# A change to a kernel

A Trainium2 kernel in raw Bass. Each change is traced through the code before it is run; then its result is given, and at the end why.

## The kernel

This version passes the check below. Parts that the changes do not touch are left out, as marked.

~~~python
from contextlib import ExitStack
import concourse.bass as bass
from concourse import mybir
F32 = mybir.dt.float32
F16 = mybir.dt.float16
BF16 = mybir.dt.bfloat16
U16 = mybir.dt.uint16
U32 = mybir.dt.uint32
ALU = mybir.AluOpType
ACT = mybir.ActivationFunctionType
AX = mybir.AxisListType
P = 128
FP8_MAX = 448.0
FP8_LEAST = 2.0 ** -6
AMAX_LEAST = 1e-12
LN_EPS = 1e-5
KEEP4 = 2.0 ** 20
EXPONENT = 0x7F800000
EXPONENT16 = 0x7F80
HALF16 = 0x0040
WEIGHT_TOP = 2.0 ** 14
WEIGHT_LEAST = 2.0 ** -100
Z_DOWN = 2.0 ** -9
def gated_block(nc, x_in, ctx_in, mask_in, g_xattn, g_ffn, U_in, V_in, W1_in, b1_in, W2_in, b2_in, out):
    B, S, D = x_in.shape
    K, _, R = U_in.shape
    KR = K * R
    T = S // P
    C = D // P
    E = KR // P
    assert T == C == E == 4 and D == KR == 512 and ctx_in.shape[1] == D
    W = T * D
    HW = W // 2
    with ExitStack() as stack:
        def sb(name, shape, dt=F32):
            return stack.enter_context(nc.sbuf_tensor(name, shape, dt))
        def sem(name):
            return stack.enter_context(nc.semaphore(name))
        x = sb("x", [P, B * T, D])
        xn = sb("xn", [P, B, W])
        cx = sb("cx", [P, B, W])
        xq = sb("xq", [P, T, D], F16)
        cq = sb("cq", [P, C, D], F16)
        xqT = sb("xqT", [P, C, S], F16)
        magic = sb("magic", [P, 2, W], BF16)
        shifted = sb("shifted", [P, 2, HW])
# ... lines 47 to 53 left out
        W1_hi, W1_lo = sb("W1_hi", [P, C, D], F16), sb("W1_lo", [P, C, D], F16)
        VT_hi, VT_lo = sb("VT_hi", [P, C, KR], F16), sb("VT_lo", [P, C, KR], F16)
        UT_hi, UT_lo = sb("UT_hi", [P, E, D], F16), sb("UT_lo", [P, E, D], F16)
        W1_raw, V_raw, VT32 = hT[:, :, :], z[:, :, :], z[:, :, :]
        U_raw = zT[:, :, :, :].rearrange("p a e s -> p (a e s)").bitcast(F32).rearrange("p (c q) -> p c q", q=KR)
        U_raw4 = U_raw.rearrange("p c (k r) -> p c k r", r=R)
        UT32 = xn[:, 0, :].rearrange("p (e d) -> p e d", d=D)
        tmask = sb("tmask", [P, B, D])
# ... lines 62 to 65 left out
        tgates = sb("tgates", [P, 2])
        ident = sb("ident", [P, P])
        ident16 = sb("ident16", [P, P], F16)
        ones = sb("ones", [3, P])
# ... lines 70 to 75 left out
        rstd = sb("rstd", [P, B + 1, T])
        nmr = sb("nmr", [P, B + 1, T])
        wsum = sb("wsum", [P, 3])
        wtop = sb("wtop", [3, 1])
        wdiag = sb("wdiag", [3, 3])
        wpow = sb("wpow", [P, 3])
        wup = sb("wup", [P, 3])
        wdown = sb("wdown", [P, 3])
        amax = sb("amax", [P, 2, B])
        amax2 = sb("amax2", [P, 2])
        atop = sb("atop", [2, 1])
        adiag = sb("adiag", [2, 2])
        aall = sb("aall", [P, 2])
        qrec = sb("qrec", [P, 2])
        qscale = sb("qscale", [P, 2])
        qscale20 = sb("qscale20", [P, 2])
# ... lines 92 to 94 left out
        top = sb("top", [P, T])
# ... lines 96 to 100 left out
        prod = [stack.enter_context(nc.psum_tensor(f"prod{t}", [P, 512], F32)) for t in range(4)]
        turn = [stack.enter_context(nc.psum_tensor(f"turn{n}", [P, 512], F32)) for n in range(3)]
        logits = stack.enter_context(nc.psum_tensor("logits", [P, 512], F32))
        top_turned, top_all = logits[:, 0:P], logits[:, P:2 * P]
        def turn_x(t):
            return turn[t % 3][:, :].bitcast(F16)[:, 0:D].rearrange("p (c s) -> p c s", s=P)
        def turn_z(t):
            return turn[(T + t) % 3][:, :].rearrange("p (c s) -> p c s", s=P)
        def turn_y(t):
            return turn[(2 * T + t) % 3][:, :].rearrange("p (c s) -> p c s", s=P)
        x_loaded = [sem(f"x_loaded{b}") for b in range(B)]
        ctx_loaded = [sem(f"ctx_loaded{b}") for b in range(B)]
        w_loaded = [sem(f"w_loaded{n}") for n in range(3)]
        small_loaded = sem("small_loaded")
        mask_loaded = sem("mask_loaded")
        out_stored = sem("out_stored")
        consts_ready = sem("consts_ready")
        ones_laid = sem("ones_laid")
        gates_ready = sem("gates_ready")
        w_summed = sem("w_summed")
        wtop_turned = sem("wtop_turned")
        wdiag_ready = sem("wdiag_ready")
        wall_ready = sem("wall_ready")
        wscale_ready = sem("wscale_ready")
        v_turned = sem("v_turned")
        v_out = sem("v_out")
        u_turned = sem("u_turned")
        u_out = sem("u_out")
        w_hi_ready = sem("w_hi_ready")
        w_lo_ready = sem("w_lo_ready")
        var_ready = sem("var_ready")
        root_ready = sem("root_ready")
        ln_ready = sem("ln_ready")
        xn_ready = sem("xn_ready")
        amax_ready = sem("amax_ready")
        atop_turned = sem("atop_turned")
        adiag_ready = sem("adiag_ready")
        aall_ready = sem("aall_ready")
        mask_added = sem("mask_added")
        tmask_ready = sem("tmask_ready")
        qscale_ready = sem("qscale_ready")
        x_scaled = sem("x_scaled")
        ctx_scaled = sem("ctx_scaled")
        xq_ready = sem("xq_ready")
        cq_ready = sem("cq_ready")
        xq_turned = sem("xq_turned")
        xqT_ready = sem("xqT_ready")
        attn_ready = sem("attn_ready")
        x1_ready = sem("x1_ready")
        y_ready = sem("y_ready")
        y_turned = sem("y_turned")
        y_hi_ready = sem("y_hi_ready")
        y_lo_ready = sem("y_lo_ready")
# ... lines 154 to 168 left out
        def _(sp):
            def load_x(b):
                sp.dma_start(x[:, b * T:(b + 1) * T, :],
                             x_in[b].rearrange("(t p) d -> p t d", p=P)).then_inc(x_loaded[b], 16)
            def load_ctx(b):
                sp.dma_start(cx[:, b, :].rearrange("p (c n) -> p c n", n=D),
                             ctx_in[b].rearrange("(c p) n -> p c n", p=P)).then_inc(ctx_loaded[b], 16)
            for b in range(B):
                load_x(b)
                load_ctx(b)
            sp.dma_start(W1_raw, W1_in.rearrange("(c p) e -> p c e", p=P)).then_inc(w_loaded[0], 16)
            sp.dma_start(V_raw, V_in.rearrange("k r d -> (k r) d").rearrange("(e p) d -> p e d", p=P))\
              .then_inc(w_loaded[1], 16)
            sp.dma_start(tmask[:, :, :].rearrange("p b d -> p (b d)"),
                         mask_in.rearrange("b o d -> o (b d)").to_broadcast([P, B * D])).then_inc(mask_loaded, 16)
            for c in range(C):
                sp.dma_start(U_raw4[:, c], U_in[:, c * P:(c + 1) * P, :].rearrange("k p r -> p k r"))\
                  .then_inc(w_loaded[2], 16)
            for b in range(B):
                for t in range(T):
                    sp.wait_ge(result_ready, T * b + t + 1)
                    sp.dma_start(out[b, t * P:(t + 1) * P, :], x[:, b * T + t, :]).then_inc(out_stored, 16)
            sp.wait_ge(out_stored, 16 * B * T)
        @block.gpsimd
        def _(pool):
            for m in (ident, ident16):
                nc.gpsimd.memset(m[:, :], 0.0).then_inc(ones_laid, 1)
            nc.gpsimd.memset(ones[:, :], 1.0)
            nc.gpsimd.memset(minus_half[:, :], -0.5)
# ... lines 198 to 202 left out
            def inverse_root(n, slot):
                pool.wait_ge(var_ready, n + 1)
                nc.gpsimd.tensor_tensor(root[:, slot, :], ve[:, slot, :], minus_half[:, :], ALU.pow)\
                  .then_inc(root_ready, 1)
            def add_mask(b):
                pool.wait_ge(xn_ready, b + 1)
                for t in range(T):
                    xt = x[:, b * T + t, :]
                    nc.gpsimd.tensor_tensor(xt, xt, tmask[:, b, :], ALU.add).then_inc(mask_added, 1)
            for b in range(B):
                inverse_root(b, b)
            pool.wait_ge(gates_ready, 1)
            pool.wait_ge(mask_loaded, 16)
            nc.gpsimd.tensor_scalar(tmask[:, :, :], tmask[:, :, :], tgates[:, 0:1], 1.0, ALU.mult, ALU.mult)\
              .then_inc(tmask_ready, 1)
            pool.wait_ge(tmask_ready, 1)
            add_mask(0)
            inverse_root(B, B)
            for b in range(1, B):
                add_mask(b)
                inverse_root(B + b, B)
        @block.scalar
        def _(act):
            act.dma_start(gates[:, 0:1], g_xattn.unsqueeze(0).to_broadcast([P, 1])).then_inc(small_loaded, 16)
            act.dma_start(gates[:, 1:2], g_ffn.unsqueeze(0).to_broadcast([P, 1])).then_inc(small_loaded, 16)
            act.dma_start(b2[:, :], b2_in.unsqueeze(0).to_broadcast([P, K])).then_inc(small_loaded, 16)
            act.dma_start(b1[:, :], b1_in.rearrange("(c p) -> p c", p=P),
                          allow_slow_non_contiguous=True).then_inc(small_loaded, 16)
            act.dma_start(W2[:, :, :], W2_in.rearrange("(c p) k -> p c k", p=P)).then_inc(small_loaded, 16)
            def norm_x(b):
                act.wait_ge(ln_ready, b + 1)
                for t in range(T):
                    last = nc.scalar.activation(xn[:, b, t * D:(t + 1) * D], x[:, b * T + t, :], ACT.Identity,
                                                bias=nmr[:, b, t:t + 1], scale=rstd[:, b, t:t + 1])
                last.then_inc(xn_ready, 1)
            def sum_abs(n, raw, junk):
                nc.scalar.activation(junk.bitcast(BF16), raw, ACT.Abs, accum_out=wsum[:, n:n + 1])\
                  .then_inc(w_summed, 1)
            def hi_part(n, hi, raw):
                act.wait_ge(w_summed, n + 1)
                nc.scalar.activation(hi[:, :, :], raw, ACT.Copy, scale=wup[:, n:n + 1]).then_inc(w_hi_ready, 1)
            def scale_half(b, which, h):
                if b:
                    act.wait_ge((xq_ready, cq_ready)[which], 2 * b)
                src = (xn, cx)[which][:, b, h * HW:(h + 1) * HW]
                nc.scalar.activation(magic[:, which, h * HW:(h + 1) * HW], src, ACT.Copy,
                                     scale=qscale20[:, which:which + 1])\
                  .then_inc((x_scaled, ctx_scaled)[which], 1)
                nc.scalar.activation(src, src, ACT.Copy, scale=qscale[:, which:which + 1])\
                  .then_inc((x_scaled, ctx_scaled)[which], 1)
            def turn_out_x(b, tiles=range(T)):
                for t in tiles:
                    act.wait_ge(xq_turned, T * b + t + 1)
                    nc.scalar.activation(xqT[:, :, t * P:(t + 1) * P], turn_x(t), ACT.Copy).then_inc(xqT_ready, 1)
            def norm_x1(b):
                act.wait_ge(ln_ready, B + b + 1)
                for t in range(T + 2):
                    if t < T:
                        nc.scalar.activation(y[:, t, :], x[:, b * T + t, :], ACT.Identity,
                                             bias=nmr[:, B, t:t + 1], scale=rstd[:, B, t:t + 1]).then_inc(y_ready, 1)
                    if t >= 2:
                        act.wait_ge(y_turned, T * b + t - 1)
                        nc.scalar.activation(yT_hi[:, :, (t - 2) * P:(t - 1) * P], turn_y(t - 2), ACT.Copy)\
                          .then_inc(y_hi_ready, 1)
            def relu_h(b, chunks):
                for c in chunks:
                    act.wait_ge(h_ready, C * b + c + 1)
                    nc.scalar.activation(hT[:, c, :], prod[c][:, :], ACT.Relu,
                                         bias=b1[:, c:c + 1], scale=wdown[:, 0:1]).then_inc(relu_ready, 1)
            def exp_low(b):
                act.wait_ge(low_ready, b + 1)
                nc.scalar.activation(ex[:, :, :], low[:, :, :], ACT.Exp).then_inc(ex_ready, 1)
            def hi_z(b):
                for t in range(T):
                    act.wait_ge(z_turned, T * b + t + 1)
                    nc.scalar.activation(zT_hi[:, :, t * P:(t + 1) * P], turn_z(t), ACT.Copy)\
                      .then_inc(z_hi_ready, 1)
            for b in range(B):
                norm_x(b)
            act.wait_ge(small_loaded, 5 * 16)
            nc.scalar.activation(tgates[:, :], gates[:, :], ACT.Tanh).then_inc(gates_ready, 1)
            act.wait_ge(w_loaded[0], 16)
            sum_abs(0, W1_raw, W1_hi[:, :, :])
            act.wait_ge(w_loaded[1], 16)
            sum_abs(1, V_raw, VT_hi[:, :, :])
            act.wait_ge(qscale_ready, 2)
            for which in (1, 0):
                for h in range(2):
                    scale_half(0, which, h)
            act.wait_ge(v_turned, C)
            act.wait_ge(w_summed, 2)
            for c in range(C):
                last = nc.scalar.activation(VT32[:, c, :], prod[c][:, :], ACT.Copy)
            last.then_inc(v_out, 1)
            act.wait_ge(w_loaded[2], 16 * C)
            sum_abs(2, U_raw, UT_hi[:, :, :])
            turn_out_x(0, (0, 1))
            turn_out_x(0, (2, 3))
            act.wait_ge(wscale_ready, 1)
            hi_part(0, W1_hi, W1_raw)
            act.wait_ge(xq_ready, 2)
            for e in range(E):
                act.wait_ge(u_turned, e + 1)
                nc.scalar.activation(UT32[:, e, :], prod[e][:, :], ACT.Copy).then_inc(u_out, 1)
            norm_x1(0)
            act.wait_ge(v_out, 1)
# ... lines 309 to 332 left out
        def _(dve):
            v = nc.vector
            done = [0]
            def link(ins):
                done[0] += 1
                ins.then_inc(dve_done, 1)
            def join(but=0):
                dve.wait_ge(dve_done, done[0] - but)
            def lo_part(n, lo, raw, hi):
                dve.wait_ge(w_hi_ready, n + 1)
                v.scalar_tensor_tensor(lo[:, :, :], raw, wup[:, n:n + 1], hi[:, :, :], ALU.mult, ALU.subtract)\
                 .then_inc(w_lo_ready, 1)
            def over_partitions(n, top, diag, turned, ready):
                dve.wait_ge(turned, 1)
                link(v.tensor_reduce(top[:, :], top_turned[0:n, :], AX.X, ALU.max))
                join()
                v.tensor_scalar(diag[:, :], ident[0:n, 0:n], top[:, :], None, ALU.mult).then_inc(ready, 1)
            def moments(b, slot):
                for t in range(T):
                    link(v.bn_stats(bn[:, t, :], x[:, b * T + t, :]))
                moments_end(slot)
            def moments_end(slot):
                for t in range(T):
                    join(T - 1)
                    link(v.bn_aggr(mv[:, slot, t, :], bn[:, t, :]))
                join()
                v.tensor_scalar(ve[:, slot, :], mv[:, slot, :, 1], LN_EPS, None, ALU.add).then_inc(var_ready, 1)
            def norms(n, slot):
                dve.wait_ge(root_ready, n + 1)
                dve.wait_ge(var_ready, n + 1)
                link(v.tensor_tensor(newt[:, :], root[:, slot, :], root[:, slot, :], ALU.mult))
                join()
                link(v.tensor_tensor(newt[:, :], newt[:, :], ve[:, slot, :], ALU.mult))
                join()
                link(v.tensor_scalar(newt[:, :], newt[:, :], -0.5, 1.5, ALU.mult, ALU.add))
                join()
                link(v.tensor_tensor(rstd[:, slot, :], root[:, slot, :], newt[:, :], ALU.mult))
                join()
                v.scalar_tensor_tensor(nmr[:, slot, :], mv[:, slot, :, 0], -1.0, rstd[:, slot, :],
                                       ALU.mult, ALU.mult).then_inc(ln_ready, 1)
            def x_max(b):
                dve.wait_ge(xn_ready, b + 1)
                link(v.tensor_reduce(amax[:, 0, b:b + 1], xn[:, b, :], AX.X, ALU.max, apply_absolute_value=True))
            def ctx_max(b):
                dve.wait_ge(ctx_loaded[b], 16)
                link(v.tensor_reduce(amax[:, 1, b:b + 1], cx[:, b, :], AX.X, ALU.max, apply_absolute_value=True))
            def quantise(dst, src, which, halves, scaled, count, ready):
                k = len(halves)
                part = [slice(h * HW, (h + 1) * HW) for h in halves]
                m = [magic[:, which, p] for p in part]
                for i in range(k):
                    dve.wait_ge(scaled, count + 2 * halves[i] + 1)
                    link(v.tensor_scalar(m[i].bitcast(U16), m[i].bitcast(U16), EXPONENT16, HALF16,
                                         ALU.bitwise_and, ALU.bitwise_or))
                least = 1.5 * FP8_LEAST * KEEP4
                for i in range(k):
                    join(k - 1)
                    dve.wait_ge(scaled, count + 2 * halves[i] + 2)
                    link(v.scalar_tensor_tensor(shifted[:, halves[i], :], m[i], least, src[:, part[i]],
                                                ALU.max, ALU.add))
                for i in range(k):
                    join(k - 1)
                    link(v.scalar_tensor_tensor(dst[:, part[i]], m[i], least, shifted[:, halves[i], :],
                                                ALU.max, ALU.subtract))
                for i in range(k):
                    join(k - 1 - i)
                    v.tensor_scalar(dst[:, part[i]], dst[:, part[i]], FP8_MAX, -FP8_MAX, ALU.min, ALU.max)\
                     .then_inc(ready, 1)
            xq2 = xq[:, :, :].rearrange("p t d -> p (t d)")
            cq2 = cq[:, :, :].rearrange("p c n -> p (c n)")
            def quantise_x(b, halves=(0, 1)):
                dve.wait_ge(xq_turned, T * b)
                quantise(xq2, xn[:, b, :], 0, halves, x_scaled, 4 * b, xq_ready)
            def quantise_ctx(b, halves=(0, 1)):
                dve.wait_ge(attn_ready, T * b)
                quantise(cq2, cx[:, b, :], 1, halves, ctx_scaled, 4 * b, cq_ready)
            def add_attn(b, t):
                dve.wait_ge(attn_ready, T * b + t + 1)
                dve.wait_ge(mask_added, T * b + t + 1)
                xt = x[:, b * T + t, :]
                v.scalar_tensor_tensor(xt, prod[t][:, :], undo_a[:, :], xt, ALU.mult, ALU.add)\
                 .then_inc(x1_ready, 1)
                dve.wait_ge(x1_ready, T * b + t + 1)
                link(v.bn_stats(bn[:, t, :], xt))
            def lo_y(b, t):
                dve.wait_ge(y_hi_ready, T * b + t + 1)
                here = slice(t * P, (t + 1) * P)
                v.tensor_tensor(yT_lo[:, :, here], turn_y(t), yT_hi[:, :, here], ALU.subtract)\
                 .then_inc(y_lo_ready, 1)
            def softmax_down(b):
                dve.wait_ge(logits_ready, b + 1)
                lg = logits[:, 0:T * K].rearrange("p (t k) -> p t k", k=K)
                link(v.tensor_tensor(logit[:, :, :], lg, b2[:, :].unsqueeze(1).to_broadcast([P, T, K]), ALU.add))
                join()
                link(v.tensor_reduce(top[:, :], logit[:, :, :], AX.X, ALU.max))
                join()
                v.tensor_tensor(low[:, :, :], logit[:, :, :], top[:, :].unsqueeze(2).to_broadcast([P, T, K]),
                                ALU.subtract).then_inc(low_ready, 1)
            def softmax_up(b):
                dve.wait_ge(ex_ready, b + 1)
                link(v.tensor_reduce(tot[:, :], ex[:, :, :], AX.X, ALU.add))
                join()
                link(v.reciprocal(rtot[:, :], tot[:, :]))
                join()
                link(v.tensor_tensor(alpha[:, :, :], ex[:, :, :], rtot[:, :].unsqueeze(2).to_broadcast([P, T, K]),
                                     ALU.mult))
                join()
            def weigh(b, t):
                dve.wait_ge(vy_ready, T * b + t + 1)
                if t == 0:
                    dve.wait_ge(z_turned, T * b)
                v.scalar_tensor_tensor(z[:, t, :].rearrange("p (k r) -> p k r", r=R),
                                       prod[t][:, :].rearrange("p (k r) -> p k r", r=R), Z_DOWN,
                                       alpha[:, t, :].unsqueeze(2).to_broadcast([P, K, R]),
                                       ALU.mult, ALU.mult).then_inc(z_ready, 1)
            def lo_z(b, t):
                dve.wait_ge(z_hi_ready, T * b + t + 1)
                here = slice(t * P, (t + 1) * P)
                v.tensor_tensor(zT_lo[:, :, here], turn_z(t), zT_hi[:, :, here], ALU.subtract)\
                 .then_inc(z_lo_ready, 1)
            def add_ffn(b, t):
                dve.wait_ge(o_ready, T * b + t + 1)
                xt = x[:, b * T + t, :]
                v.scalar_tensor_tensor(xt, prod[t][:, :], undo_o[:, :], xt, ALU.mult, ALU.add)\
                 .then_inc(result_ready, 1)
            for b in range(B):
                dve.wait_ge(x_loaded[b], 16)
                moments(b, b)
                if b:
                    x_max(b - 1)
                ctx_max(b)
                norms(b, b)
            x_max(B - 1)
            join()
            v.tensor_reduce(amax2[:, :], amax[:, :, :], AX.X, ALU.max).then_inc(amax_ready, 1)
            dve.wait_ge(consts_ready, 2)
            over_partitions(2, atop, adiag, atop_turned, adiag_ready)
            dve.wait_ge(aall_ready, 1)
            link(v.tensor_scalar(aall[:, :], top_all[:, 0:2], AMAX_LEAST, None, ALU.max))
            join()
            link(v.reciprocal(qrec[:, :], aall[:, :]))
            join()
            v.tensor_scalar(qscale20[:, :], qrec[:, :], -FP8_MAX, KEEP4, ALU.mult, ALU.mult).then_inc(qscale_ready, 1)
            v.tensor_scalar(qscale[:, :], qrec[:, :], -FP8_MAX, None, ALU.mult).then_inc(qscale_ready, 1)
            link(v.tensor_scalar(aall[:, :], aall[:, :], 1.0 / FP8_MAX, None, ALU.mult))
            dve.wait_ge(gates_ready, 1)
            join()
            link(v.tensor_tensor(undo_a[:, :], aall[:, 0:1], aall[:, 1:2], ALU.mult))
            join()
            link(v.tensor_tensor(undo_a[:, :], undo_a[:, :], tgates[:, 0:1], ALU.mult))
            quantise_ctx(0, (0,))
            quantise_ctx(0, (1,))
            quantise_x(0, (0,))
            over_partitions(3, wtop, wdiag, wtop_turned, wdiag_ready)
            quantise_x(0, (1,))
            dve.wait_ge(wall_ready, 1)
            link(v.tensor_scalar(wpow[:, :], top_all[:, 0:3], WEIGHT_LEAST, None, ALU.max))
            join()
            link(v.tensor_scalar(wpow[:, :].bitcast(U32), wpow[:, :].bitcast(U32), EXPONENT, None, ALU.bitwise_and))
            join()
            link(v.reciprocal(wup[:, :], wpow[:, :]))
            link(v.tensor_scalar(wdown[:, :], wpow[:, :], 1.0 / WEIGHT_TOP, None, ALU.mult))
            join()
            v.tensor_scalar(wup[:, :], wup[:, :], WEIGHT_TOP, None, ALU.mult).then_inc(wscale_ready, 1)
            add_attn(0, 0)
            add_attn(0, 1)
# ... lines 499 to 503 left out
            link(v.tensor_tensor(undo_o[:, :], undo_o[:, :], tgates[:, 1:2], ALU.mult))
            dve.wait_ge(wscale_ready, 1)
            norms(B, B)
            lo_part(0, W1_lo, W1_raw, W1_hi)
            for t in range(T):
                lo_y(0, t)
            lo_part(1, VT_lo, VT32, VT_hi)
            lo_part(2, UT_lo, UT32, UT_hi)
            for b in range(B):
                ahead = b + 1 < B
                if ahead:
# ... lines 515 to 534 left out
                    add_attn(b + 1, 3)
                    moments_end(B)
                    norms(B + b + 1, B)
                add_ffn(b, 0)
                add_ffn(b, 1)
                add_ffn(b, 2)
                if ahead:
# ... lines 542 to 545 left out
        def _(pe):
            mm, transpose = nc.tensor.matmul, nc.tensor.transpose
            def turn_tile(dst, src, eye):
                for c in range(4):
                    last = transpose(dst[:, c, :], src[:, c * P:(c + 1) * P], eye)
                return last
# ... lines 552 to 559 left out
                    last = mm(dst, a_lo(c), m_hi(c), start=False, stop=(c == 3))
                    next(between, None)
                return last
            def spread(src, n, top, diag, turned, wanted, ready, meanwhile=None):
                transpose(top_turned[0:n, :], src, ident[:, :]).then_inc(turned, 1)
                if meanwhile:
                    meanwhile()
                pe.wait_ge(wanted, 1)
                mm(top_all[:, 0:n], ones[0:n, :], diag[:, :], start=True, stop=True).then_inc(ready, 1)
            pe.wait_ge(consts_ready, 2)
            pe.wait_ge(w_loaded[1], 16)
            for c in range(C):
                for e in range(E):
                    last = transpose(prod[c][:, e * P:(e + 1) * P], V_raw[:, e, c * P:(c + 1) * P], ident[:, :])
                last.then_inc(v_turned, 1)
            pe.wait_ge(amax_ready, 1)
            spread(amax2[:, :], 2, atop, adiag, atop_turned, adiag_ready, aall_ready)
            def turn_xq(b, tiles=range(T)):
                for t in tiles:
                    pe.wait_ge(xq_ready, 2 * b + t // 2 + 1)
                    if t == 3:
                        pe.wait_ge(xqT_ready, T * b + 1)
                    elif b:
                        pe.wait_ge(y_lo_ready, T * (b - 1) + t + 2)
                    turn_tile(turn_x(t), xq[:, t, :], ident16[:, :]).then_inc(xq_turned, 1)
            def attend(b, t):
                if t == 0:
                    pe.wait_ge(cq_ready, 2 * b + 2)
                if b:
                    pe.wait_ge(z_ready, T * (b - 1) + t + 1)
                pe.wait_ge(xqT_ready, T * b + t + 1)
                for c in range(C):
                    last = mm(prod[t][:, :], xqT[:, c, t * P:(t + 1) * P], cq[:, c, :],
                              start=(c == 0), stop=(c == C - 1))
                last.then_inc(attn_ready, 1)
            def turn_y1(b, t):
                pe.wait_ge(y_ready, T * b + t + 1)
                if t == 3:
                    pe.wait_ge(y_lo_ready, T * b + 1)
                elif b:
                    pe.wait_ge(z_lo_ready, T * (b - 1) + t + 2)
                turn_tile(turn_y(t), y[:, t, :], ident[:, :]).then_inc(y_turned, 1)
            def hidden(b):
                pe.wait_ge(y_lo_ready, T * b + T)
                for e in range(C):
                    if b:
                        pe.wait_ge(result_ready, T * (b - 1) + e + 1)
                    cols = slice(e * P, (e + 1) * P)
                    three_pass(prod[e][:, :], lambda c: W1_hi[:, c, cols], lambda c: W1_lo[:, c, cols],
                               lambda c: yT_hi[:, c, :], lambda c: yT_lo[:, c, :]).then_inc(h_ready, 1)
            def v_products(b, t, between=()):
                rows = slice(t * P, (t + 1) * P)
                three_pass(prod[t][:, :], lambda c: yT_hi[:, c, rows], lambda c: yT_lo[:, c, rows],
                           lambda c: VT_hi[:, c, :], lambda c: VT_lo[:, c, :], between).then_inc(vy_ready, 1)
            def logit_products(b):
                for t in range(T):
                    for c in range(C):
                        last = mm(logits[:, t * K:(t + 1) * K], hT[:, c, t * P:(t + 1) * P], W2[:, c, :],
                                  start=(c == 0), stop=(c == C - 1))
                        if (t, c) == (T - 1, C - 1):
                            last.then_inc(logits_ready, 1)
                        if c % 2:
                            yield
            def turn_z1(b, t, ahead):
                pe.wait_ge(z_ready, T * b + t + 1)
                if t == 3:
                    pe.wait_ge(z_lo_ready, T * b + 1)
                elif ahead:
                    pe.wait_ge(xqT_ready, T * (b + 1) + t + 2)
                turn_tile(turn_z(t), z[:, t, :], ident[:, :]).then_inc(z_turned, 1)
            def o_products(b, t, ahead):
                pe.wait_ge(z_lo_ready, T * b + t + 1)
                if ahead:
                    pe.wait_ge(x1_ready, T * (b + 1) + t + 1)
                rows = slice(t * P, (t + 1) * P)
                three_pass(prod[t][:, :], lambda c: zT_hi[:, c, rows], lambda c: zT_lo[:, c, rows],
                           lambda c: UT_hi[:, c, :], lambda c: UT_lo[:, c, :]).then_inc(o_ready, 1)
            pe.wait_ge(v_out, 1)
            pe.wait_ge(w_summed, 3)
            pe.wait_ge(qscale_ready, 1)
            spread(wsum[:, :], 3, wtop, wdiag, wtop_turned, wdiag_ready, wall_ready, lambda: turn_xq(0, (0, 1)))
            attend(0, 0)
            attend(0, 1)
            turn_xq(0, (2, 3))
# ... lines 644 to 689 left out
_INS = ["x", "ctx_2048", "mask_Bx1xS2_ff0", "g_xattn", "g_ffn", "L0_ffn_U", "L0_ffn_V", "L0_ffn_W1", "L0_ffn_b1",
        "L0_ffn_W2", "L0_ffn_b2"]
def kernel(**inputs):
# ... lines 693 to 697 left out
    for name in _INS:
        a = np.ascontiguousarray(inputs[name])
        arrays[f"in_{name}"] = a
        args.append(nc.dram_tensor(f"in_{name}", a.shape, mybir.dt.from_np(a.dtype), kind="ExternalInput").ap())
    out = nc.dram_tensor("out", arrays["in_x"].shape, F32, kind="ExternalOutput").ap()
# ... lines 703 to 706 left out
~~~

## The check

Each version is built for the chip and then run in the instruction-level simulator with its race detector on. The run must end, and the outputs must be finite and agree with the reference within bounds. A version can fail by a data race, a semaphore race, a deadlock, NaN or inf, wrong values, a read of memory that it has not written, or a refusal by the build. The simulator fills memory that was never written with NaN and refuses most reads of bytes that still belong to an earlier tile.

## Change 1, to the kernel above

~~~diff
--- before.py
+++ after.py
@@ -17,6 +17,7 @@
 KEEP4 = 2.0 ** 20
 EXPONENT = 0x7F800000
 EXPONENT16 = 0x7F80
+LEAST16 = 1.5 * FP8_LEAST * KEEP4
 HALF16 = 0x0040
 WEIGHT_TOP = 2.0 ** 14
 WEIGHT_LEAST = 2.0 ** -100
@@ -54,6 +55,8 @@
         W1_hi, W1_lo = sb("W1_hi", [P, C, D], F16), sb("W1_lo", [P, C, D], F16)
         VT_hi, VT_lo = sb("VT_hi", [P, C, KR], F16), sb("VT_lo", [P, C, KR], F16)
         UT_hi, UT_lo = sb("UT_hi", [P, E, D], F16), sb("UT_lo", [P, E, D], F16)
+        xq2 = xq[:, :, :].rearrange("p t d -> p (t d)")
+        cq2 = cq[:, :, :].rearrange("p c n -> p (c n)")
         W1_raw, V_raw, VT32 = hT[:, :, :], z[:, :, :], z[:, :, :]
         U_raw = zT[:, :, :, :].rearrange("p a e s -> p (a e s)").bitcast(F32).rearrange("p (c q) -> p c q", q=KR)
         U_raw4 = U_raw.rearrange("p c (k r) -> p c k r", r=R)
@@ -83,8 +86,7 @@
         wdown = sb("wdown", [P, 3])
         amax = sb("amax", [P, 2, B])
         amax2 = sb("amax2", [P, 2])
-        atop = sb("atop", [2, 1])
-        adiag = sb("adiag", [2, 2])
+        atop = [sb("atop_x", [1, 1]), sb("atop_ctx", [1, 1])]
         aall = sb("aall", [P, 2])
         qrec = sb("qrec", [P, 2])
         qscale = sb("qscale", [P, 2])
@@ -101,17 +103,20 @@
         prod = [stack.enter_context(nc.psum_tensor(f"prod{t}", [P, 512], F32)) for t in range(4)]
         turn = [stack.enter_context(nc.psum_tensor(f"turn{n}", [P, 512], F32)) for n in range(3)]
         logits = stack.enter_context(nc.psum_tensor("logits", [P, 512], F32))
-        top_turned, top_all = logits[:, 0:P], logits[:, P:2 * P]
+        turned_at, all_at = [slice(n * P, (n + 1) * P) for n in range(3)], [slice(384, 385), slice(385, 386),
+                                                                            slice(386, 389)]
         def turn_x(t):
             return turn[t % 3][:, :].bitcast(F16)[:, 0:D].rearrange("p (c s) -> p c s", s=P)
         def turn_z(t):
             return turn[(T + t) % 3][:, :].rearrange("p (c s) -> p c s", s=P)
         def turn_y(t):
             return turn[(2 * T + t) % 3][:, :].rearrange("p (c s) -> p c s", s=P)
+        x_begun = sem("x_begun")
         x_loaded = [sem(f"x_loaded{b}") for b in range(B)]
         ctx_loaded = [sem(f"ctx_loaded{b}") for b in range(B)]
         w_loaded = [sem(f"w_loaded{n}") for n in range(3)]
         small_loaded = sem("small_loaded")
+        mask_begun = sem("mask_begun")
         mask_loaded = sem("mask_loaded")
         out_stored = sem("out_stored")
         consts_ready = sem("consts_ready")
@@ -126,28 +131,32 @@
         v_out = sem("v_out")
         u_turned = sem("u_turned")
         u_out = sem("u_out")
+        w_scaled = sem("w_scaled")
         w_hi_ready = sem("w_hi_ready")
         w_lo_ready = sem("w_lo_ready")
         var_ready = sem("var_ready")
         root_ready = sem("root_ready")
         ln_ready = sem("ln_ready")
         xn_ready = sem("xn_ready")
-        amax_ready = sem("amax_ready")
-        atop_turned = sem("atop_turned")
-        adiag_ready = sem("adiag_ready")
-        aall_ready = sem("aall_ready")
+        amax_ready = [sem("amax_x_ready"), sem("amax_ctx_ready")]
+        atop_turned = [sem("atop_x_turned"), sem("atop_ctx_turned")]
+        atop_ready = [sem("atop_x_ready"), sem("atop_ctx_ready")]
+        aall_ready = [sem("aall_x_ready"), sem("aall_ctx_ready")]
         mask_added = sem("mask_added")
         tmask_ready = sem("tmask_ready")
-        qscale_ready = sem("qscale_ready")
+        qscale_ready = [sem("qscale_x_ready"), sem("qscale_ctx_ready")]
         x_scaled = sem("x_scaled")
         ctx_scaled = sem("ctx_scaled")
+        shifted_ready = sem("shifted_ready")
+        grid_ready = sem("grid_ready")
         xq_ready = sem("xq_ready")
         cq_ready = sem("cq_ready")
         xq_turned = sem("xq_turned")
         xqT_ready = sem("xqT_ready")
         attn_ready = sem("attn_ready")
         x1_ready = sem("x1_ready")
-        y_ready = sem("y_ready")
+        y_even_ready = sem("y_even_ready")
+        y_odd_ready = sem("y_odd_ready")
         y_turned = sem("y_turned")
         y_hi_ready = sem("y_hi_ready")
         y_lo_ready = sem("y_lo_ready")
@@ -173,17 +182,23 @@
             def load_ctx(b):
                 sp.dma_start(cx[:, b, :].rearrange("p (c n) -> p c n", n=D),
                              ctx_in[b].rearrange("(c p) n -> p c n", p=P)).then_inc(ctx_loaded[b], 16)
-            for b in range(B):
+            for t in range(0, T, 2):
+                sp.dma_start(x[:, t:t + 2, :], x_in[0, t * P:(t + 2) * P, :].rearrange("(t p) d -> p t d", p=P))\
+                  .then_inc(x_loaded[0] if t else x_begun, 16)
+            for b in range(1, B):
                 load_x(b)
-                load_ctx(b)
+                load_ctx(b - 1)
+            load_ctx(B - 1)
+            sp.dma_start(tmask[:, 0, :], mask_in[0].to_broadcast([P, D])).then_inc(mask_begun, 16)
             sp.dma_start(W1_raw, W1_in.rearrange("(c p) e -> p c e", p=P)).then_inc(w_loaded[0], 16)
             sp.dma_start(V_raw, V_in.rearrange("k r d -> (k r) d").rearrange("(e p) d -> p e d", p=P))\
               .then_inc(w_loaded[1], 16)
-            sp.dma_start(tmask[:, :, :].rearrange("p b d -> p (b d)"),
-                         mask_in.rearrange("b o d -> o (b d)").to_broadcast([P, B * D])).then_inc(mask_loaded, 16)
             for c in range(C):
                 sp.dma_start(U_raw4[:, c], U_in[:, c * P:(c + 1) * P, :].rearrange("k p r -> p k r"))\
                   .then_inc(w_loaded[2], 16)
+            sp.dma_start(tmask[:, 1:, :].rearrange("p b d -> p (b d)"),
+                         mask_in[1:].rearrange("b o d -> o (b d)").to_broadcast([P, (B - 1) * D]))\
+              .then_inc(mask_loaded, 16)
             for b in range(B):
                 for t in range(T):
                     sp.wait_ge(result_ready, T * b + t + 1)
@@ -209,15 +224,37 @@
                 for t in range(T):
                     xt = x[:, b * T + t, :]
                     nc.gpsimd.tensor_tensor(xt, xt, tmask[:, b, :], ALU.add).then_inc(mask_added, 1)
+            def grid(n, part, which, dst):
+                pool.wait_ge(shifted_ready, n + 1)
+                nc.gpsimd.tensor_tensor(dst[:, part], magic[:, which, part], shifted[:, n % 2, :], ALU.subtract)\
+                  .then_inc(grid_ready, 1)
+            def lo_part(n, lo, raw, hi):
+                pool.wait_ge(w_hi_ready, n + 1)
+                nc.gpsimd.tensor_scalar(raw, raw, wup[:, n:n + 1], 1.0, ALU.mult, ALU.mult).then_inc(w_scaled, 1)
+                pool.wait_ge(w_scaled, n + 1)
+                nc.gpsimd.tensor_tensor(lo[:, :, :], raw, hi[:, :, :], ALU.subtract).then_inc(w_lo_ready, 1)
+            def scale_mask(b):
+                nc.gpsimd.tensor_scalar(tmask[:, b, :], tmask[:, b, :], tgates[:, 0:1], 1.0, ALU.mult, ALU.mult)\
+                  .then_inc(tmask_ready, 1)
             for b in range(B):
                 inverse_root(b, b)
             pool.wait_ge(gates_ready, 1)
-            pool.wait_ge(mask_loaded, 16)
-            nc.gpsimd.tensor_scalar(tmask[:, :, :], tmask[:, :, :], tgates[:, 0:1], 1.0, ALU.mult, ALU.mult)\
-              .then_inc(tmask_ready, 1)
+            pool.wait_ge(mask_begun, 16)
+            scale_mask(0)
             pool.wait_ge(tmask_ready, 1)
             add_mask(0)
+            halves = [slice(0, HW), slice(HW, W)]
+            grid(0, halves[0], 1, cq2)
+            grid(1, halves[1], 1, cq2)
+            grid(2, halves[1], 0, xq2)
+            lo_part(0, W1_lo, W1_raw, W1_hi)
             inverse_root(B, B)
+            lo_part(1, VT_lo, VT32, VT_hi)
+            lo_part(2, UT_lo, UT32, UT_hi)
+            pool.wait_ge(mask_loaded, 16)
+            for b in range(1, B):
+                scale_mask(b)
+            pool.wait_ge(tmask_ready, B)
             for b in range(1, B):
                 add_mask(b)
                 inverse_root(B + b, B)
@@ -257,9 +294,9 @@
             def norm_x1(b):
                 act.wait_ge(ln_ready, B + b + 1)
                 for t in range(T + 2):
-                    if t < T:
+                    if t < T and t % 2 == 0:
                         nc.scalar.activation(y[:, t, :], x[:, b * T + t, :], ACT.Identity,
-                                             bias=nmr[:, B, t:t + 1], scale=rstd[:, B, t:t + 1]).then_inc(y_ready, 1)
+                                             bias=nmr[:, B, t:t + 1], scale=rstd[:, B, t:t + 1]).then_inc(y_even_ready, 1)
                     if t >= 2:
                         act.wait_ge(y_turned, T * b + t - 1)
                         nc.scalar.activation(yT_hi[:, :, (t - 2) * P:(t - 1) * P], turn_y(t - 2), ACT.Copy)\
@@ -277,25 +314,29 @@
                     act.wait_ge(z_turned, T * b + t + 1)
                     nc.scalar.activation(zT_hi[:, :, t * P:(t + 1) * P], turn_z(t), ACT.Copy)\
                       .then_inc(z_hi_ready, 1)
-            for b in range(B):
-                norm_x(b)
+            norm_x(0)
+            norm_x(1)
             act.wait_ge(small_loaded, 5 * 16)
             nc.scalar.activation(tgates[:, :], gates[:, :], ACT.Tanh).then_inc(gates_ready, 1)
+            norm_x(2)
+            norm_x(3)
             act.wait_ge(w_loaded[0], 16)
             sum_abs(0, W1_raw, W1_hi[:, :, :])
             act.wait_ge(w_loaded[1], 16)
             sum_abs(1, V_raw, VT_hi[:, :, :])
-            act.wait_ge(qscale_ready, 2)
-            for which in (1, 0):
-                for h in range(2):
-                    scale_half(0, which, h)
+            act.wait_ge(qscale_ready[1], 2)
+            scale_half(0, 1, 0)
+            scale_half(0, 1, 1)
+            act.wait_ge(qscale_ready[0], 2)
+            scale_half(0, 0, 1)
+            scale_half(0, 0, 0)
+            act.wait_ge(w_loaded[2], 16 * C)
+            sum_abs(2, U_raw, UT_hi[:, :, :])
             act.wait_ge(v_turned, C)
             act.wait_ge(w_summed, 2)
             for c in range(C):
                 last = nc.scalar.activation(VT32[:, c, :], prod[c][:, :], ACT.Copy)
             last.then_inc(v_out, 1)
-            act.wait_ge(w_loaded[2], 16 * C)
-            sum_abs(2, U_raw, UT_hi[:, :, :])
             turn_out_x(0, (0, 1))
             turn_out_x(0, (2, 3))
             act.wait_ge(wscale_ready, 1)
@@ -338,17 +379,25 @@
                 ins.then_inc(dve_done, 1)
             def join(but=0):
                 dve.wait_ge(dve_done, done[0] - but)
-            def lo_part(n, lo, raw, hi):
-                dve.wait_ge(w_hi_ready, n + 1)
-                v.scalar_tensor_tensor(lo[:, :, :], raw, wup[:, n:n + 1], hi[:, :, :], ALU.mult, ALU.subtract)\
-                 .then_inc(w_lo_ready, 1)
-            def over_partitions(n, top, diag, turned, ready):
-                dve.wait_ge(turned, 1)
-                link(v.tensor_reduce(top[:, :], top_turned[0:n, :], AX.X, ALU.max))
-                join()
-                v.tensor_scalar(diag[:, :], ident[0:n, 0:n], top[:, :], None, ALU.mult).then_inc(ready, 1)
+            def top_x_or_ctx(which):
+                dve.wait_ge(atop_turned[which], 1)
+                v.tensor_reduce(atop[which][:, :], logits[0:1, turned_at[which]], AX.X, ALU.max)\
+                 .then_inc(atop_ready[which], 1)
+            def scales(which):
+                here = slice(which, which + 1)
+                dve.wait_ge(aall_ready[which], 1)
+                link(v.tensor_scalar(aall[:, here], logits[:, all_at[which]], AMAX_LEAST, None, ALU.max))
+                join()
+                link(v.reciprocal(qrec[:, here], aall[:, here]))
+                join()
+                v.tensor_scalar(qscale20[:, here], qrec[:, here], -FP8_MAX, KEEP4, ALU.mult, ALU.mult)\
+                 .then_inc(qscale_ready[which], 1)
+                v.tensor_scalar(qscale[:, here], qrec[:, here], -FP8_MAX, None, ALU.mult)\
+                 .then_inc(qscale_ready[which], 1)
             def moments(b, slot):
                 for t in range(T):
+                    if (b, t) == (0, 2):
+                        dve.wait_ge(x_loaded[0], 16)
                     link(v.bn_stats(bn[:, t, :], x[:, b * T + t, :]))
                 moments_end(slot)
             def moments_end(slot):
@@ -376,7 +425,11 @@
             def ctx_max(b):
                 dve.wait_ge(ctx_loaded[b], 16)
                 link(v.tensor_reduce(amax[:, 1, b:b + 1], cx[:, b, :], AX.X, ALU.max, apply_absolute_value=True))
-            def quantise(dst, src, which, halves, scaled, count, ready):
+            def all_max(which):
+                join()
+                v.tensor_reduce(amax2[:, which:which + 1], amax[:, which, :], AX.X, ALU.max)\
+                 .then_inc(amax_ready[which], 1)
+            def quantise(dst, src, which, halves, scaled, count, ready, slot=0):
                 k = len(halves)
                 part = [slice(h * HW, (h + 1) * HW) for h in halves]
                 m = [magic[:, which, p] for p in part]
@@ -384,28 +437,43 @@
                     dve.wait_ge(scaled, count + 2 * halves[i] + 1)
                     link(v.tensor_scalar(m[i].bitcast(U16), m[i].bitcast(U16), EXPONENT16, HALF16,
                                          ALU.bitwise_and, ALU.bitwise_or))
-                least = 1.5 * FP8_LEAST * KEEP4
                 for i in range(k):
                     join(k - 1)
                     dve.wait_ge(scaled, count + 2 * halves[i] + 2)
-                    link(v.scalar_tensor_tensor(shifted[:, halves[i], :], m[i], least, src[:, part[i]],
+                    link(v.scalar_tensor_tensor(shifted[:, slot + i, :], m[i], LEAST16, src[:, part[i]],
                                                 ALU.max, ALU.add))
                 for i in range(k):
                     join(k - 1)
-                    link(v.scalar_tensor_tensor(dst[:, part[i]], m[i], least, shifted[:, halves[i], :],
+                    link(v.scalar_tensor_tensor(dst[:, part[i]], m[i], LEAST16, shifted[:, slot + i, :],
                                                 ALU.max, ALU.subtract))
                 for i in range(k):
                     join(k - 1 - i)
                     v.tensor_scalar(dst[:, part[i]], dst[:, part[i]], FP8_MAX, -FP8_MAX, ALU.min, ALU.max)\
                      .then_inc(ready, 1)
-            xq2 = xq[:, :, :].rearrange("p t d -> p (t d)")
-            cq2 = cq[:, :, :].rearrange("p c n -> p (c n)")
+            def begin_grid(n, part, which):
+                scaled = (x_scaled, ctx_scaled)[which]
+                m = magic[:, which, part]
+                at = (0, 2, 0)[n]
+                dve.wait_ge(scaled, at + 1)
+                link(v.tensor_scalar(m.bitcast(U16), m.bitcast(U16), EXPONENT16, HALF16,
+                                     ALU.bitwise_and, ALU.bitwise_or))
+                join()
+                link(v.tensor_scalar(m, m, LEAST16, None, ALU.max))
+                join()
+                dve.wait_ge(scaled, at + 2)
+                if n >= 2:
+                    dve.wait_ge(grid_ready, n - 1)
+                v.tensor_tensor(shifted[:, n % 2, :], m, (xn, cx)[which][:, 0, part], ALU.add)\
+                 .then_inc(shifted_ready, 1)
+            def end_grid(n, part, dst, ready):
+                dve.wait_ge(grid_ready, n + 1)
+                v.tensor_scalar(dst[:, part], dst[:, part], FP8_MAX, -FP8_MAX, ALU.min, ALU.max).then_inc(ready, 1)
             def quantise_x(b, halves=(0, 1)):
                 dve.wait_ge(xq_turned, T * b)
                 quantise(xq2, xn[:, b, :], 0, halves, x_scaled, 4 * b, xq_ready)
             def quantise_ctx(b, halves=(0, 1)):
                 dve.wait_ge(attn_ready, T * b)
-                quantise(cq2, cx[:, b, :], 1, halves, ctx_scaled, 4 * b, cq_ready)
+                quantise(cq2, cx[:, b, :], 1, halves, ctx_scaled, 4 * b, cq_ready, halves[0])
             def add_attn(b, t):
                 dve.wait_ge(attn_ready, T * b + t + 1)
                 dve.wait_ge(mask_added, T * b + t + 1)
@@ -414,6 +482,11 @@
                  .then_inc(x1_ready, 1)
                 dve.wait_ge(x1_ready, T * b + t + 1)
                 link(v.bn_stats(bn[:, t, :], xt))
+            def odd_y(b):
+                dve.wait_ge(ln_ready, B + b + 1)
+                for t in range(1, T, 2):
+                    v.tensor_scalar(y[:, t, :], x[:, b * T + t, :], rstd[:, B, t:t + 1], nmr[:, B, t:t + 1],
+                                    ALU.mult, ALU.add).then_inc(y_odd_ready, 1)
             def lo_y(b, t):
                 dve.wait_ge(y_hi_ready, T * b + t + 1)
                 here = slice(t * P, (t + 1) * P)
@@ -456,37 +529,44 @@
                 v.scalar_tensor_tensor(xt, prod[t][:, :], undo_o[:, :], xt, ALU.mult, ALU.add)\
                  .then_inc(result_ready, 1)
             for b in range(B):
-                dve.wait_ge(x_loaded[b], 16)
+                dve.wait_ge(x_loaded[b] if b else x_begun, 16)
                 moments(b, b)
                 if b:
                     x_max(b - 1)
-                ctx_max(b)
                 norms(b, b)
+                if b:
+                    ctx_max(b - 1)
+            ctx_max(B - 1)
+            all_max(1)
             x_max(B - 1)
-            join()
-            v.tensor_reduce(amax2[:, :], amax[:, :, :], AX.X, ALU.max).then_inc(amax_ready, 1)
-            dve.wait_ge(consts_ready, 2)
-            over_partitions(2, atop, adiag, atop_turned, adiag_ready)
-            dve.wait_ge(aall_ready, 1)
-            link(v.tensor_scalar(aall[:, :], top_all[:, 0:2], AMAX_LEAST, None, ALU.max))
-            join()
-            link(v.reciprocal(qrec[:, :], aall[:, :]))
-            join()
-            v.tensor_scalar(qscale20[:, :], qrec[:, :], -FP8_MAX, KEEP4, ALU.mult, ALU.mult).then_inc(qscale_ready, 1)
-            v.tensor_scalar(qscale[:, :], qrec[:, :], -FP8_MAX, None, ALU.mult).then_inc(qscale_ready, 1)
+            all_max(0)
+            top_x_or_ctx(1)
+            top_x_or_ctx(0)
+            scales(1)
+            scales(0)
+            dve.wait_ge(qscale_ready[0], 2)
             link(v.tensor_scalar(aall[:, :], aall[:, :], 1.0 / FP8_MAX, None, ALU.mult))
             dve.wait_ge(gates_ready, 1)
             join()
             link(v.tensor_tensor(undo_a[:, :], aall[:, 0:1], aall[:, 1:2], ALU.mult))
             join()
             link(v.tensor_tensor(undo_a[:, :], undo_a[:, :], tgates[:, 0:1], ALU.mult))
-            quantise_ctx(0, (0,))
-            quantise_ctx(0, (1,))
-            quantise_x(0, (0,))
-            over_partitions(3, wtop, wdiag, wtop_turned, wdiag_ready)
-            quantise_x(0, (1,))
+            halves = [slice(0, HW), slice(HW, W)]
+            begin_grid(0, halves[0], 1)
+            begin_grid(1, halves[1], 1)
+            end_grid(0, halves[0], cq2, cq_ready)
+            begin_grid(2, halves[1], 0)
+            end_grid(1, halves[1], cq2, cq_ready)
+            dve.wait_ge(grid_ready, 2)
+            quantise(xq2, xn[:, 0, :], 0, (0,), x_scaled, 2, xq_ready, slot=1)
+            dve.wait_ge(wtop_turned, 1)
+            link(v.tensor_reduce(wtop[:, :], logits[0:3, turned_at[2]], AX.X, ALU.max))
+            dve.wait_ge(consts_ready, 2)
+            join()
+            v.tensor_scalar(wdiag[:, :], ident[0:3, 0:3], wtop[:, :], None, ALU.mult).then_inc(wdiag_ready, 1)
+            end_grid(2, halves[1], xq2, xq_ready)
             dve.wait_ge(wall_ready, 1)
-            link(v.tensor_scalar(wpow[:, :], top_all[:, 0:3], WEIGHT_LEAST, None, ALU.max))
+            link(v.tensor_scalar(wpow[:, :], logits[:, all_at[2]], WEIGHT_LEAST, None, ALU.max))
             join()
             link(v.tensor_scalar(wpow[:, :].bitcast(U32), wpow[:, :].bitcast(U32), EXPONENT, None, ALU.bitwise_and))
             join()
@@ -504,11 +584,9 @@
             link(v.tensor_tensor(undo_o[:, :], undo_o[:, :], tgates[:, 1:2], ALU.mult))
             dve.wait_ge(wscale_ready, 1)
             norms(B, B)
-            lo_part(0, W1_lo, W1_raw, W1_hi)
+            odd_y(0)
             for t in range(T):
                 lo_y(0, t)
-            lo_part(1, VT_lo, VT32, VT_hi)
-            lo_part(2, UT_lo, UT32, UT_hi)
             for b in range(B):
                 ahead = b + 1 < B
                 if ahead:
@@ -535,6 +613,7 @@
                     add_attn(b + 1, 3)
                     moments_end(B)
                     norms(B + b + 1, B)
+                    odd_y(b + 1)
                 add_ffn(b, 0)
                 add_ffn(b, 1)
                 add_ffn(b, 2)
@@ -560,20 +639,24 @@
                     last = mm(dst, a_lo(c), m_hi(c), start=False, stop=(c == 3))
                     next(between, None)
                 return last
-            def spread(src, n, top, diag, turned, wanted, ready, meanwhile=None):
-                transpose(top_turned[0:n, :], src, ident[:, :]).then_inc(turned, 1)
-                if meanwhile:
-                    meanwhile()
-                pe.wait_ge(wanted, 1)
-                mm(top_all[:, 0:n], ones[0:n, :], diag[:, :], start=True, stop=True).then_inc(ready, 1)
+            def spread_max(which):
+                pe.wait_ge(amax_ready[which], 1)
+                transpose(logits[0:1, turned_at[which]], amax2[:, which:which + 1], ident[:, :])\
+                    .then_inc(atop_turned[which], 1)
+            def spread_max_end(which):
+                pe.wait_ge(atop_ready[which], 1)
+                mm(logits[:, all_at[which]], ones[0:1, :], atop[which][:, :], start=True, stop=True)\
+                    .then_inc(aall_ready[which], 1)
             pe.wait_ge(consts_ready, 2)
             pe.wait_ge(w_loaded[1], 16)
             for c in range(C):
                 for e in range(E):
                     last = transpose(prod[c][:, e * P:(e + 1) * P], V_raw[:, e, c * P:(c + 1) * P], ident[:, :])
                 last.then_inc(v_turned, 1)
-            pe.wait_ge(amax_ready, 1)
-            spread(amax2[:, :], 2, atop, adiag, atop_turned, adiag_ready, aall_ready)
+            spread_max(1)
+            spread_max(0)
+            spread_max_end(1)
+            spread_max_end(0)
             def turn_xq(b, tiles=range(T)):
                 for t in tiles:
                     pe.wait_ge(xq_ready, 2 * b + t // 2 + 1)
@@ -593,7 +676,7 @@
                               start=(c == 0), stop=(c == C - 1))
                 last.then_inc(attn_ready, 1)
             def turn_y1(b, t):
-                pe.wait_ge(y_ready, T * b + t + 1)
+                pe.wait_ge((y_even_ready, y_odd_ready)[t % 2], T // 2 * b + t // 2 + 1)
                 if t == 3:
                     pe.wait_ge(y_lo_ready, T * b + 1)
                 elif b:
@@ -636,8 +719,10 @@
                            lambda c: UT_hi[:, c, :], lambda c: UT_lo[:, c, :]).then_inc(o_ready, 1)
             pe.wait_ge(v_out, 1)
             pe.wait_ge(w_summed, 3)
-            pe.wait_ge(qscale_ready, 1)
-            spread(wsum[:, :], 3, wtop, wdiag, wtop_turned, wdiag_ready, wall_ready, lambda: turn_xq(0, (0, 1)))
+            transpose(logits[0:3, turned_at[2]], wsum[:, :], ident[:, :]).then_inc(wtop_turned, 1)
+            turn_xq(0, (0, 1))
+            pe.wait_ge(wdiag_ready, 1)
+            mm(logits[:, all_at[2]], ones[:, :], wdiag[:, :], start=True, stop=True).then_inc(wall_ready, 1)
             attend(0, 0)
             attend(0, 1)
             turn_xq(0, (2, 3))
~~~

### Trace

1. The hunks, in order.
   - `LEAST16`, and `xq2`/`cq2` move outward.
   - `atop` becomes two [1,1] tensors and `adiag` goes.
   - `logits` is cut into `turned_at` (0:128, 128:256, 256:384) and `all_at` (384, 385, 386:389).
   - New semaphores: `x_begun`, `mask_begun`, `w_scaled`, `shifted_ready`, `grid_ready`, `y_even_ready`, `y_odd_ready`. The amax/atop/aall/qscale semaphores become pairs.
   - SP splits the x[0] and mask loads and reorders the ctx loads.
   - Pool gains `grid`, `lo_part` and `scale_mask`.
   - ACT reorders its setup and keeps only even y tiles.
   - DVE gains `top_x_or_ctx`, `scales`, `all_max`, `begin_grid`, `end_grid`, `odd_y`; `quantise` gets `slot`.
   - PE replaces `spread` by `spread_max`/`spread_max_end` and an open-coded weight spread.

2. Loads. Is x[0] read early? Tiles 0 and 1 raise `x_begun` to 16, and tiles 2 and 3 raise `x_loaded[0]` to 16. `moments(0,0)` starts after `x_begun`, and at (0,2) waits `x_loaded[0]`. ACT follows `ln_ready`, hence both. Each semaphore has one DMA, so no partial count mixes. `tmask[:,0]` waits `mask_begun`, and the rest waits `mask_loaded`. `tmask_ready` goes to 1, then B, all from Pool. `norm_x(2)` and `norm_x(3)` fit B=4; the value of B is not printed.

3. Grid counts. ACT scales ctx half 0 (`ctx_scaled` 1, 2), ctx half 1 (3, 4), x half 1 (`x_scaled` 1, 2), x half 0 (3, 4). `begin_grid` uses `at` = 0, 2, 0, so it waits 1/2, 3/4, 1/2. `quantise(... (0,), x_scaled, 2 ...)` waits 3 and 4. These agree.

4. `shifted` slots. n=0 writes slot 0, n=1 slot 1. n=2 reuses slot 0 after `grid_ready` 1. The plain quantise takes slot 1 after `grid_ready` 2, so Pool has read it. Before anything later writes slot 0, `end_grid(2)` has waited `grid_ready` 3. LEAST16 is 1.5·2^14, exact in bf16, so storing the maximum back in `magic` loses nothing. `xq_ready` reaches 1 with half 0, then 2 with half 1, which suits `t // 2 + 1`. No failure here.

5. `lo_part` on Pool scales `raw` in place. Can ACT still be reading it? `pool.wait_ge(w_hi_ready, n + 1)` follows the ACT read. The next Pool instruction waits `w_scaled` n+1. All operands are SBUF, legal for GpSimd. `hT` and `z` are overwritten later by ReLU and `weigh`; the PE waits on `w_lo_ready` that would order those are in omitted lines, so no verdict is drawn from them. For deadlock: `inverse_root(B,B)` stands before `lo_part(1)`, and ACT's `norm_x1(0)`, which precedes the printed `act.wait_ge(v_out, 1)`, needs that root, not `lo_part(1)`. There is no printed cycle.

6. Odd y. DVE writes y[1] and y[3] after `ln_ready` B+b+1; PE waits `y_odd_ready` 2b+1 and 2b+2 for t=1, 3, and `y_even_ready` 2b+1 and 2b+2 for t=0, 2. ACT at t=3 waits `y_turned` 2, which needs y[1], and `odd_y(0)` precedes `lo_y`. PE's t=3 wants `y_lo_ready` 1, which DVE gives after `odd_y`. For the next b, `lo_y(b,3)` follows `y_turned` of all four tiles, so the old y has been read.

7. The removed `pe.wait_ge(qscale_ready, 1)` before the weight transpose. Can that transpose meet DVE's reads in `scales`? PE waits `v_out`; ACT raises it after `act.wait_ge(qscale_ready[0], 2)`, which DVE raises after both reads of `all_at`. So the order holds transitively. Afterwards transpose, `wtop_turned`, reduce, `wdiag_ready`, matmul and `wall_ready` form a chain.

8. The two maximum chains share `logits`, one 2 KiB bank (512 fp32). The slices are disjoint in bytes: ctx turns into [0:1, 128:256], x into [0:1, 0:128]. But both lie in partition 0, quadrant 0. The Trainium skill's PSUM page says a TensorE write and a VectorE read on one bank and quadrant at once collide even at disjoint columns, and that the guard belongs on bank and quadrant, not address.

9. Is such an overlap excluded? DVE issues `all_max(1)`, `x_max(B-1)`, `all_max(0)`, `top_x_or_ctx(1)`, `top_x_or_ctx(0)`. PE issues `spread_max(1)`, `spread_max(0)`, `spread_max_end(1)`, `spread_max_end(0)`. `amax_ready[0]` from `all_max(0)` releases PE's write to logits[0:1, 0:128]. The very next DVE instruction waits only `atop_turned[1]`, already given while `x_max` ran if PE had finished the V transposes, and reads logits[0:1, 128:256]. Nothing makes the read wait for the x transpose, or the transpose wait for `atop_ready[1]`. The two start off the same event.

10. Next pair: `atop_ready[1]` releases the matmul into logits[:, 385:386], all quadrants. Meanwhile DVE, having `atop_turned[0]`, reduces logits[0:1, 0:128]. Again no wait joins them.

11. Third pair: the x matmul into column 384 waits `atop_ready[0]`, and `aall_ready[1]` lets DVE's `scales(1)` read logits[:, 385:386] on 128 partitions. No semaphore orders that read against the x matmul. The old code had one transpose, one reduce, one matmul and one read in a chain, so this bank had no such overlap in that stage.

12. Values. `start=True` clears written bits in the bank but not data, and every matmul here is a single start/stop group, so results do not depend on lost bits. Transposes overwrite their own columns. `aall[:, here]` is joined before the reciprocal, and the in-place scaling of `aall` follows `qscale_ready[0]` 2. No wrong value arises in program order.

13. Weighing. Counts, slots and queue order close on printed lines. Besides what step 5 leaves to omitted lines, the one place left open is `logits`: three pairs of TensorE write and VectorE read in one bank and quadrant, unordered, the first two off a common event. Disjoint columns would save it only if the detector compares bytes alone. The forecast is a data race by PSUM bank conflict, first at `spread_max(0)` against `top_x_or_ctx(1)`, with moderate confidence.

Verdict before the run: it fails with a data race (chance of passing: 40 in 100).

### Result

The version failed with a data race.

~~~text
PsumBankConflict: PSUM bank conflict (core 0): PE WRITE(logits) and the earlier DVE READ(logits) both use PSUM bank 7, partitions 0-31, and nothing orders them: the earlier instruction is DVE instruction #67 and engine PE is only synchronized with DVE instructions through #66.
Prior Instruction I-562 : DVE TensorReduce wait:S[atop_ctx_turned]>=1 out=[dt.float32@atop_ctx_set:[[1, 1], [1, 1]]] in=[dt.float32@logits_set+128:[[512, 1], [1, 128]]] op=AluOpType.max axis=AxisListType.X  update:S[atop_ctx_ready]++1
Current Instruction I-1142 :  PE Matmult wait:S[amax_x_ready]>=1 out=[dt.float32@logits_set:[[512, 1], [1, 128]]] in=[dt.float32@ident_set:[[128, 128], [1, 128]], dt.float32@amax2_set:[[2, 128], [1, 1]]] start_tensor_calc=True stop_tensor_calc=True is_transpose=True tile_size=(128, 32) tile_position=(0, 0)  update:S[atop_x_turned]++1
~~~

## Trying a fix

Step 9 found it: the PE write on `amax_x_ready` is `spread_max(0)`, DVE instruction #67 is `top_x_or_ctx(1)`, and PE is synchronized only through #66. Both use bank 7. The repair must also order the pairs of steps 10 and 11, so the x chain follows the ctx chain's last read.

~~~diff
--- before.py
+++ after.py
@@ -542,6 +542,6 @@
             all_max(0)
             top_x_or_ctx(1)
+            scales(1)
             top_x_or_ctx(0)
-            scales(1)
             scales(0)
             dve.wait_ge(qscale_ready[0], 2)
@@ -655,6 +655,7 @@
                 last.then_inc(v_turned, 1)
             spread_max(1)
+            spread_max_end(1)
+            pe.wait_ge(qscale_ready[1], 1)
             spread_max(0)
-            spread_max_end(1)
             spread_max_end(0)
             def turn_xq(b, tiles=range(T)):
~~~

`qscale_ready[1]` rises after the joined read of column 385, so the x transpose follows both ctx reads, and from there each write and read of `logits` waits for the one before. Both engines take ctx first, so no wait cycle arises; moving only one side would deadlock. The weight transpose stays ordered through `v_out`. The remaining risk is a fault that this one hid, such as Pool's `lo_part` against left-out waits. Chance of passing: 80 in 100.

The patched version passed the check.

The run confirms that chaining the two maximum stages ends the bank conflict, and that no hidden fault shows; the patched version was not run on a chip. It cures the fault but gives up the overlap of the two chains; separate banks, such as idle `turn` tensors, would keep it. The forecast's "moving only one side would deadlock" is false for DVE: by the printed lines its new order closes no wait cycle with the old PE order, though `spread_max(0)` would still be unordered against `top_x_or_ctx(1)`. Moving only the PE side would deadlock, as the forecast says. Neither hunk was tested alone.

## Why change 1 failed

The rule that decides is the one on the Trainium skill's PSUM page: TensorE writes and VectorE reads are guarded by bank and quadrant, so disjoint columns do not separate them. Before the change a single chain protected `logits`: transpose, `atop_turned`, reduce, `adiag_ready`, matmul, `aall_ready`, read.

A chip would likely be harmed when the two overlap in time (not run): the PSUM page says such a pair raises `PSUM_COLLISION`, status 1004, and colliding reads mostly return wrong data.

The trace in hindsight. The forecast was right. Step 9 decided it by naming the pair that the run printed. Steps 10 and 11 named two further unordered pairs in the same bank; the failing run stopped at the first, so no run showed them separately, and the patched version orders all three. The doubt in step 13, whether the detector "compares bytes alone", is settled: it goes by bank and partitions. Step 5 left the later overwriting of `hT` and `z` open because of omitted lines; the patched version keeps the Pool `lo_part` unchanged and passes.

To carry over. When one reduction chain is split into two that share a PSUM bank, check every TensorE write of one chain against every VectorE read of the other by bank and quadrant: disjoint columns do not separate them; a wait, another bank or another quadrant does.
